# Router logits as a four-unit split-precision PSUM accumulation with block-diagonal weights, token order made natural throughout

A Trainium2 kernel in raw Bass, reviewed for correctness before it was run.

## The reference

~~~python
import numpy as np
import jax
import jax.numpy as jnp
def _softmax(x, axis=-1):
    return jax.nn.softmax(x, axis=axis)
def _gelu(x):
    return jax.nn.gelu(x, approximate=True)
def _silu(x):
    return jax.nn.silu(x)
def _sigmoid(x):
    return jax.nn.sigmoid(x)
def _layernorm(x, axis=-1, eps=1e-05):
    m = jnp.mean(x, axis=axis, keepdims=True)
    v = jnp.var(x, axis=axis, keepdims=True)
    return (x - m) / jnp.sqrt(v + eps)
def _scatter_add(tgt, idx, src, axis=0):
    return tgt.at[idx].add(src)
def _segment_sum(src, seg, n):
    return jax.ops.segment_sum(src, seg, n)
kernel_name = 'mk_adj_ffn_d1_adj_r2_8a59fe'
def setup_inputs(seed: int=0):
    np.random.seed(seed)
    _w = jnp.asarray
    def _rec_inputs():
        import jax
        import jax.numpy as jnp
        _gk = jax.random.key(seed)
        x = 7.22e-05 + 1 * jax.random.normal(jax.random.fold_in(_gk, 1), (8, 2048, 128), jnp.float32)
        _w = (1.0 + jnp.arange(2048, dtype=jnp.float32)) ** (-0.5)
        _w = _w / _w.mean()
        _pij = jnp.clip(0.00390625 * _w[:, None] * _w[None, :], 0.0, 1.0)
        _a = jax.random.uniform(jax.random.fold_in(_gk, 2), (2048, 2048)) < _pij
        _a = jnp.logical_or(_a, jnp.swapaxes(_a, -1, -2))
        _a = jnp.logical_or(_a, jnp.eye(2048, dtype=bool))
        _af = _a.astype(jnp.float32)
        _af = _af * jax.random.uniform(jax.random.fold_in(_gk, 3), (2048, 2048), jnp.float32, 0.05, 0.119748)
        adj = _af
        return (x, adj)
    x, adj = _rec_inputs()
    def _L0_gnn_setup():
        import jax, jax.numpy as jnp
        import numpy as np
        B, N, F_IN, F_OUT = (8, 2048, 128, 128)
        key = jax.random.key(seed)
        k1, k2, k3 = jax.random.split(key, 3)
        H = jax.random.normal(k1, (B, N, F_IN), dtype=jnp.float32)
        W = jax.random.normal(k2, (F_IN, F_OUT), dtype=jnp.float32) * (1.0 / np.sqrt(F_IN))
        A = jax.random.normal(k3, (N, N), dtype=jnp.float32) * (1.414 * np.sqrt(2.0 / (N + N)))
        return {'H': H, 'W': W, 'A': A}
    _L0_gnn_all = _L0_gnn_setup()
    _L0_gnn_in = {k: v for k, v in _L0_gnn_all.items() if k in ('W',)}
    del _L0_gnn_all
    def _L0_ffn_setup():
        import jax, jax.numpy as jnp
        import numpy as np
        NUM_EXPERTS = 8
        TOP_K = 2
        B, S, D = (8, 4096, 128)
        def _moe(tokens, router_w, w1, b1, w2, b2):
            N = tokens.shape[0]
            E = router_w.shape[0]
            logits = tokens.astype(jnp.float32) @ router_w.astype(jnp.float32).T
            probs = jax.nn.softmax(logits, axis=-1)
            rw, re = jax.lax.top_k(probs, TOP_K)
            if TOP_K > 1:
                rw = rw / jnp.maximum(rw.sum(-1, keepdims=True), 1e-12)
            rw = rw.astype(tokens.dtype)
            combine = jnp.zeros((N, E), tokens.dtype).at[jnp.arange(N)[:, None], re].set(rw)
            out = tokens
            for e in range(E):
                h = jax.nn.gelu(tokens @ w1[e] + b1[e], approximate=False)
                y = h @ w2[e] + b2[e]
                out = out + combine[:, e:e + 1] * y
            return out
        key = jax.random.key(seed)
        ks = jax.random.split(key, 4)
        scale = 1.0 / np.sqrt(D).astype(np.float32)
        return {'input_embeddings': jax.random.normal(ks[0], (B, S, D), jnp.float32), 'router_w': jax.random.normal(ks[1], (NUM_EXPERTS, D), jnp.float32) * scale, 'w1': jax.random.normal(ks[2], (NUM_EXPERTS, D, D), jnp.float32) * scale, 'b1': jnp.zeros((NUM_EXPERTS, D), jnp.float32), 'w2': jax.random.normal(ks[3], (NUM_EXPERTS, D, D), jnp.float32) * scale, 'b2': jnp.zeros((NUM_EXPERTS, D), jnp.float32)}
    _L0_ffn_all = _L0_ffn_setup()
    _L0_ffn_in = {k: v for k, v in _L0_ffn_all.items() if k in ('router_w', 'w1', 'b1', 'w2', 'b2')}
    del _L0_ffn_all
    return {'x': x, 'adj': adj, 'L0_gnn_W': _L0_gnn_in['W'], 'L0_ffn_router_w': _L0_ffn_in['router_w'], 'L0_ffn_w1': _L0_ffn_in['w1'], 'L0_ffn_b1': _L0_ffn_in['b1'], 'L0_ffn_w2': _L0_ffn_in['w2'], 'L0_ffn_b2': _L0_ffn_in['b2']}
def reference(x, adj, L0_gnn_W, L0_ffn_router_w, L0_ffn_w1, L0_ffn_b1, L0_ffn_w2, L0_ffn_b2):
    import jax
    import jax.numpy as jnp
    def _L0_gnn_ref(H, W, A):
        import jax, jax.numpy as jnp
        import numpy as np
        B, N, F_IN, F_OUT = (8, 2048, 128, 128)
        HW = jnp.einsum('bnf,fo->bno', H, W)
        A_norm = jax.nn.relu((A + A.T) * 0.5)
        D = jnp.sum(A_norm, axis=1)
        D_safe = jnp.where(D > 0, D, 1.0)
        d_inv_sqrt = jnp.where(D > 0, D_safe ** (-0.5), 0.0)
        DAD = d_inv_sqrt[:, None] * A_norm * d_inv_sqrt[None, :]
        L_norm = jnp.eye(N, dtype=H.dtype) - DAD
        out = jnp.einsum('nm,bmo->bno', L_norm, HW)
        return jax.nn.relu(out)
    def _L0_ffn_ref(input_embeddings, router_w, w1, b1, w2, b2):
        import jax, jax.numpy as jnp
        import numpy as np
        NUM_EXPERTS = 8
        TOP_K = 2
        B, S, D = (8, 4096, 128)
        def _moe(tokens, router_w, w1, b1, w2, b2):
            N = tokens.shape[0]
            E = router_w.shape[0]
            logits = tokens.astype(jnp.float32) @ router_w.astype(jnp.float32).T
            probs = jax.nn.softmax(logits, axis=-1)
            rw, re = jax.lax.top_k(probs, TOP_K)
            if TOP_K > 1:
                rw = rw / jnp.maximum(rw.sum(-1, keepdims=True), 1e-12)
            rw = rw.astype(tokens.dtype)
            combine = jnp.zeros((N, E), tokens.dtype).at[jnp.arange(N)[:, None], re].set(rw)
            out = tokens
            for e in range(E):
                h = jax.nn.gelu(tokens @ w1[e] + b1[e], approximate=False)
                y = h @ w2[e] + b2[e]
                out = out + combine[:, e:e + 1] * y
            return out
        b, s, d = input_embeddings.shape
        tokens = input_embeddings.reshape(b * s, d)
        return _moe(tokens, router_w, w1, b1, w2, b2).reshape(b, s, d)
    x = x + _L0_gnn_ref(_layernorm(x, axis=-1), L0_gnn_W, adj)
    x = x + _L0_ffn_ref(_layernorm(x, axis=-1), L0_ffn_router_w, L0_ffn_w1, L0_ffn_b1, L0_ffn_w2, L0_ffn_b2)
    return x
_drawn_inputs = setup_inputs
def setup_inputs(seed=0):
    import zlib
    import numpy as np
    out = dict(_drawn_inputs(seed))
    spreads = {'L0_ffn_b1': (0.0, 0.354), 'L0_ffn_b2': (0.0, 0.1)}
    factors = {}
    for name, (base, spread) in spreads.items():
        noise = np.random.default_rng([zlib.crc32(name.encode()), seed]).standard_normal(out[name].shape)
        drawn = base * np.exp(spread * noise) if base else spread * noise
        out[name] = jnp.asarray(drawn.astype(out[name].dtype))
    for name, factor in factors.items():
        out[name] = (out[name] * factor).astype(out[name].dtype)
    return out
~~~

## The kernel before

This version passed the check below.

Parts that the change does not touch are left out, as marked.

~~~python
import concourse.bass as bass
from concourse import mybir
from contextlib import ExitStack
FP32 = mybir.dt.float32
FP32R = mybir.dt.float32r
ALU = mybir.AluOpType
ACT = mybir.ActivationFunctionType
AX = mybir.AxisListType
P = 128
class Plan:
    pass
def wait(eng, semaphore, n):
    if not isinstance(n, int) or n > 0:
        eng.wait_ge(semaphore, n)
def block(m, k):
    return 16 * k + m if k < 8 else 16 * m + k - 120
def gnn_moe_kernel(nc, x, adj, gnn_w, router_w, w1, b1, w2, b2, out):
    B, N, D = x.shape
    E = router_w.shape[0]
    MB = N // P
    CW = 512
    Q = CW // P
    U = 2 * MB
    v = Plan()
    v.x, v.adj, v.gnn_w, v.router_w, v.w1, v.b1, v.w2, v.b2, v.out = x, adj, gnn_w, router_w, w1, b1, w2, b2, out
    v.B, v.N, v.D, v.E, v.MB, v.CW, v.Q, v.U = B, N, D, E, MB, CW, Q, U
    v.EPS = 1e-5
    assert D == P and MB == 16 and B == 2 * Q and E == 8
    v.s_dram = nc.dram_tensor("s_scratch", (MB, P, 2, MB, P), FP32, kind="Internal").ap()
    v.z_dram = nc.dram_tensor("z_scratch", (U, P, 2, CW), FP32, kind="Internal").ap()
    v.c_dram = nc.dram_tensor("c_scratch", (U, 3 * E, CW), FP32, kind="Internal").ap()
    v.res_dram = nc.dram_tensor("res_scratch", (U, P, CW), FP32, kind="Internal").ap()
    v.by_tile = lambda t: t.rearrange("p (q g t) -> p q g t", g=4, t=32)
    v.by_group = lambda t: t.rearrange("p (g q t) -> p q g t", g=4, t=32)
    v.x_units = x.rearrange("(h q) (n p) f -> h n p q f", q=Q, p=P)
    v.out_units = out.rearrange("(h q) (n p) f -> h n p q f", q=Q, p=P)
    ctx = ExitStack()
    with ctx:
        limit = nc.sbuf_usable_end
        cursor = [nc.sbuf_base]
        def sb(name, shape, dt, at=None):
            c = cursor if at is None else at
            size = 4
            for n in shape[1:]:
# ... lines 45 to 49 left out
        def sem(name):
            return ctx.enter_context(nc.semaphore(name))
        v.banks = [ctx.enter_context(nc.psum_tensor(f"bank{i}", [P, 512], FP32)) for i in range(8)]
# ... lines 53 to 102 left out
        v.x_rstd = sb("x_rstd", [P, U, Q], FP32, at)
        v.y_scale = sb("y_scale", [P, MB, Q], FP32, at)
        assert at[0] <= limit, at
        late = at[0]
        at = [misc]
        v.x_res = sb("x_res", [P, Q, P], FP32, at)
        v.x1 = sb("x1", [P, Q, P], FP32, at)
        v.z = sb("z", [P, Q, P], FP32, at)
        v.res = sb("res", [P, Q, P], FP32, at)
        v.z_t = sb("z_t", [P, CW], FP32, at)
        v.z_hl = sb("z_hl", [P, 2, CW], FP32R, at)
        v.stats = sb("stats", [P, Q, 6], FP32, at)
        v.mv = sb("mv", [P, Q, 2], FP32, at)
        v.var_eps = sb("var_eps", [P, Q], FP32, at)
        v.rstd = sb("rstd", [P, Q], FP32, at)
        T = v.T = 4 * Q
        v.logits = sb("logits", [P, T, E], FP32, at)
        assert at[0] <= setup_at[0], at
        at = [at[0]]
# ... lines 122 to 156 left out
        R = v.R = 4
# ... lines 158 to 190 left out
def project_program(nc, sem, v):
    Q, CW, MB = v.Q, v.CW, v.MB
# ... lines 193 to 206 left out
    KEPT_RAW = pr.KEPT_RAW = 4
# ... lines 208 to 210 left out
    def place(k):
        return (0, MB - 1 - k) if k < MB else (1, k - MB)
    def slot(k):
        return k % 4 if k < MB else k % 2
    def loads_until(k):
        return 16 * (k // 4 + 1) if k < MB else 16 * (MB // 4 + (k - MB) // 2 + 1)
    def load(sp, k):
# ... lines 218 to 220 left out
        wait(sp, x_mv_done, free)
        sp.dma_start(v.x_raw[slot(k)][:, :, :], v.x_units[h, m]).then_inc(x_in[slot(k)], 16)
    def average_w(pe):
        pe.matmul(ps_p[1][:, 0:P], v.mean_of[:, :], v.gnn_w_sb[:, :], start=True, stop=True).then_inc(w_mean_done, 1)
    def centre_w(dve):
        dve.wait_ge(w_mean_done, 1)
        dve.tensor_tensor(out=v.gnn_w_sb[:, :], in0=v.gnn_w_sb[:, :], in1=ps_p[1][:, 0:P],
                          op=ALU.subtract).then_inc(w_centred, 1)
    def statistics(dve, k):
        raw = v.x_raw[slot(k)]
        dve.wait_ge(x_in[slot(k)], loads_until(k))
        for q in range(Q):
            dve.bn_stats(out=v.x_stats[:, q, :], in_=raw[:, q, :])
# ... lines 234 to 237 left out
        dve.wait_ge(x_mv_done, k + 1)
        dve.tensor_reduce(out=v.x_var[:, k, :], in_=v.x_mv[:, :, 1:3], axis=AX.X, op=ALU.add).then_inc(x_var_done, 1)
    def invert(pool, ks):
        a, b = ks[0], ks[-1] + 1
# ... lines 242 to 245 left out
    def scale_kept(pool, k):
# ... lines 247 to 250 left out
        pool.tensor_tensor(out=hw, in0=hw, in1=v.x_rstd[:, k, :, None].to_broadcast([P, Q, P]),
                           op=ALU.mult).then_inc(hw_scaled, 1)
    def wait_scaled(eng, k):
        eng.wait_ge(hw_scaled, min(k + 1, KEPT_RAW))
        if k >= KEPT_RAW:
            eng.wait_ge(hw_kept, k + 1)
    def scale_by_d(pool, k):
        _, m = place(k)
# ... lines 259 to 261 left out
    def turn_x(pe, k):
        pe.wait_ge(x_in[slot(k)], loads_until(k))
        wait(pe, xt_copied, k)
        for q in range(Q):
            last = pe.transpose(ps_x[:, q * P:(q + 1) * P], v.x_raw[slot(k)][:, q, :], v.ident[:, :])
        last.then_inc(xt_turned, 1)
    def copy_x(act, k):
        act.wait_ge(xt_turned, k + 1)
        wait(act, hw_done, k - 1)
        act.activation(v.x_t[k % 2][:, :], ps_x[:, :], ACT.Copy).then_inc(xt_copied, 1)
    def project(pe, k):
        pe.wait_ge(xt_copied, k + 1)
# ... lines 274 to 285 left out
    def keep(act, k):
        _, m = place(k)
        act.wait_ge(hw_done, k + 1)
        if k < KEPT_RAW:
            act.activation(v.hw0[:, m, :], ps_p[k][:, :], ACT.Copy).then_inc(hw_kept, 1)
        else:
            act.wait_ge(x_rstd_done, k + 1)
# ... lines 293 to 296 left out
    def scale(dve, k):
# ... lines 298 to 304 left out
        dve.tensor_tensor(out=v.y1_whole[m][:, :].rearrange("p (q f) -> p q f", f=P),
                          in0=ps_p[k][:, :].rearrange("p (q f) -> p q f", f=P),
                          in1=v.y_scale[:, m, :, None].to_broadcast([P, Q, P]), op=ALU.mult).then_inc(y1_made, 1)
    def high(act, k):
        _, m = place(k)
        act.wait_ge(y1_made, m + 1)
        act.activation(v.y1[m][:, 0, :], v.y1_whole[m][:, :], ACT.Copy).then_inc(y1_hi_done, 1)
    def low(dve, k):
        _, m = place(k)
        dve.wait_ge(y1_hi_done, m + 1)
        dve.tensor_tensor(out=v.y1[m][:, 1, :], in0=v.y1_whole[m][:, :],
                          in1=v.y1[m][:, 0, :].bitcast(FP32), op=ALU.subtract).then_inc(y1_lo_done, 1)
    pr.load, pr.average_w, pr.centre_w, pr.statistics, pr.invert = load, average_w, centre_w, statistics, invert
    pr.scale_kept, pr.scale_by_d, pr.turn_x, pr.copy_x, pr.project = scale_kept, scale_by_d, turn_x, copy_x, project
    pr.keep, pr.scale, pr.high, pr.low, pr.wait_scaled = keep, scale, high, low, wait_scaled
    return pr
def stage_program(nc, sem, v):
    MB, Q = v.MB, v.Q
# ... lines 323 to 337 left out
    def direct(u):
# ... lines 339 to 341 left out
        return v.s_tri[:, 17 * n - 120:16 * 15 + n - 120 + 1:16, :]
    def diagonal(dve, u):
        n = column(u)
        dve.wait_ge(v.deg_step, v.deg_steps_until(n))
        b = block(n, n)
        dve.scalar_tensor_tensor(out=v.s_tri[:, b, :], in0=v.ident[:, :], scalar=v.deg_neg[:, n:n + 1],
                                 in1=v.s_tri[:, b, :], op0=ALU.mult, op1=ALU.add).then_inc(diag_done, 1)
    def high_direct(act, u):
        n = column(u)
# ... lines 351 to 354 left out
        wait(act, st.stage_out[u % 2], 16 * (u // 2))
        act.activation(v.stage[u % 2][:, 0, n:MB, :], direct(u), ACT.Copy).then_inc(hi_made, 1)
    def low_direct(dve, u):
        n = column(u)
        dve.wait_ge(hi_made, st.ops_before[u] + 1)
        dve.tensor_tensor(out=v.stage[u % 2][:, 1, n:MB, :], in0=direct(u),
                          in1=v.stage[u % 2][:, 0, n:MB, :].bitcast(FP32), op=ALU.subtract).then_inc(lo_made, 1)
    def turn_group(pe, u, g):
        n, G = column(u), st.groups_before[u] + g
# ... lines 364 to 369 left out
    def high_group(act, u, g):
# ... lines 371 to 373 left out
        act.activation(v.stage[u % 2][:, 0, a:b, :].rearrange("p m f -> p (m f)"), ps_t[G % 2][:, 0:(b - a) * P],
                       ACT.Copy).then_inc(hi_made, 1)
    def low_group(dve, u, g):
        n, G = column(u), st.groups_before[u] + g
        a, b = Q * g, min(Q * g + Q, n)
        dve.wait_ge(hi_made, ops_with[G])
        dve.tensor_tensor(out=v.stage[u % 2][:, 1, a:b, :].rearrange("p m f -> p (m f)"),
                          in0=ps_t[G % 2][:, 0:(b - a) * P],
                          in1=v.stage[u % 2][:, 0, a:b, :].rearrange("p m f -> p (m f)").bitcast(FP32),
                          op=ALU.subtract).then_inc(lo_made, 1)
    st.n_groups, st.diagonal, st.high_direct, st.low_direct = n_groups, diagonal, high_direct, low_direct
    st.turn_group, st.high_group, st.low_group = turn_group, high_group, low_group
    return st
def setup_stage(nc, sem, v):
    E, MB, CW, Q, N = v.E, v.MB, v.CW, v.Q, v.N
# ... lines 389 to 405 left out
    ROWS = list(range(MB - 1, -1, -1))
    SET = [r % 3 if r < 8 else 3 + (r - 8) % 6 for r in range(MB)]
    HALVES = [(2, 0), (2, 1), (0, 0), (0, 1), (1, 0), (1, 1)]
    FREED_BY = [None, None, None, 0, 1, 2, 3, 4, 5, 5, 6, 6, 7, 7, 8, 9]
    low = low + [v.low[i][:, h * N // 2:(h + 1) * N // 2] for i, h in HALVES]
    up = up + [v.up[i][:, h * MB // 2:h * MB // 2 + MB // 2 - 1, :] for i, h in HALVES]
    PARTS = [(8, 16), (3, 8), (0, 3)]
    STEPS = 5
    LAST = 5
    EARLY_AT = ((15, 14), (13, 12))
    EARLY = 4
    SECOND_AT = (7, 5, 3, 0)
    JOBS = [2, 2, 2, 2, 1, 1, 1, 1, 1, 1, 1, 1, 0, 0, 0, 0]
# ... lines 419 to 492 left out
    def scalar(act):
        act.dma_start(v.gnn_w_sb[:, :], v.gnn_w).then_inc(small_in, 16)
        with nc.allow_non_contiguous_dma(reason="small transposed constants"):
            act.dma_start(v.rwt_sb[:, :], v.router_w.rearrange("e d -> d e")).then_inc(small_in, 16)
            act.dma_start(v.b1_sb[:, :], v.b1.rearrange("e h -> h e")).then_inc(small_in, 16)
        def relu(r, j, g):
# ... lines 499 to 592 left out
    def vector(dve):
        dve.memset(v.deg_low[:, :, :], 0.0).then_inc(zeroed, 1)
        dve.memset(v.x_mv[:, :, 2:3], v.EPS).then_inc(zeroed, 1)
        dve.wait_ge(zeroed, 2)
        def add(r, j, g):
            n = first_group[r] + g
            s = SET[r]
            dve.wait_ge(turned, n + 1)
            a, b = Q * g, min(Q * g + Q, j + 1)
            dve.tensor_tensor(out=row_part(j, a, b),
                              in0=ps_a[n % 3][:, 0:(b - a) * P].rearrange("p (a f) -> p a f", f=P),
                              in1=low[s][:, a * P:b * P].rearrange("p (a f) -> p a f", f=P),
                              op=ALU.add).then_inc(summed, 1)
        def degrees(p):
            a, b = PARTS[p]
            first = STEPS * p
            dve.wait_ge(relued, until_row(a))
            dve.tensor_reduce(out=v.deg_row[:, a:b], in_=v.deg_low[:, a:b, :], axis=AX.X, op=ALU.add).then_inc(deg_step, 1)
            dve.wait_ge(deg_step, first + 1)
            dve.wait_ge(col_done, MB - a)
            dve.tensor_tensor(out=v.deg_raw[:, a:b], in0=ps_d[p][:, a:b], in1=v.deg_row[:, a:b], op=ALU.add).then_inc(deg_step, 1)
            dve.wait_ge(deg_step, first + 2)
            dve.tensor_scalar(v.deg_none[:, a:b], v.deg_raw[:, a:b], 0.0, None, ALU.is_le).then_inc(deg_step, 1)
            dve.wait_ge(deg_step, first + 3)
            dve.scalar_tensor_tensor(out=v.deg_safe[:, a:b], in0=v.deg_raw[:, a:b], scalar=0.5, in1=v.deg_none[:, a:b],
                                     op0=ALU.mult, op1=ALU.add).then_inc(deg_step, 1)
            dve.wait_ge(deg_step, first + 4)
            dve.tensor_scalar(v.deg_neg[:, a:b], v.deg_safe[:, a:b], -2.0, None, ALU.mult).then_inc(deg_step, 1)
        def outward():
            dve.wait_ge(d_ready, len(PARTS))
            dve.tensor_scalar(v.d_out[:, :], v.d_inv[:, :], -0.5, None, ALU.mult).then_inc(d_out_made, 1)
        def y_low(m):
            dve.wait_ge(y_hi_done, MB - m)
            dve.scalar_tensor_tensor(out=v.y0_lo[:, m, :], in0=v.hw0[:, m, :], scalar=v.d_inv[:, m:m + 1],
                                     in1=v.y0_hi[:, m, :].bitcast(FP32), op0=ALU.mult,
                                     op1=ALU.subtract).then_inc(y_lo_done, 1)
        pr.centre_w(dve)
        for r, j in enumerate(ROWS):
# ... lines 631 to 662 left out
def graph_stage(nc, sem, v):
    B, E, MB, CW, Q, U, T = v.B, v.E, v.MB, v.CW, v.Q, v.U, v.T
# ... lines 665 to 669 left out
    evicted = sem("evicted")
    x_res_in = sem("x_res_in")
    x1_done = sem("x1_done")
    mv_done = sem("mv_done")
    var_done = sem("var_done")
    rstd_done = sem("rstd_done")
    z_done = sem("z_done")
    res_done = sem("res_done")
    zt_done = sem("zt_done")
    z_t_done = sem("z_t_done")
    z_hi_done = sem("z_hi_done")
    z_lo_done = sem("z_lo_done")
    logits_done = sem("logits_done")
    logits_copied = sem("logits_copied")
    route_step = sem("route_step")
    shift_done = sem("shift_done")
    exp_done = sem("exp_done")
    gate_done = sem("gate_done")
    gate_turned = sem("gate_turned")
    pad_made = sem("pad_made")
    res_out = [sem(f"res_out{h}") for h in range(2)]
    z_out = [sem(f"z_out{h}") for h in range(2)]
    gate_out = [sem(f"gate_out{h}") for h in range(2)]
    gate_last = sem("gate_last")
    v.acc_done = acc_done
    v.half_stores = [[(res_out[h], 16 * MB), (z_out[h], 16 * MB), (gate_out[h], 16 * MB - 64 * h)]
                     for h in range(2)]
    v.half_stores[1].append((gate_last, 64))
    STEPS_A, STEPS_B = 11, 6
    STEPS = STEPS_A + STEPS_B
    def half(u):
        return u // MB
    def node_block(u):
        return MB - 1 - u if u < MB else u - MB
    def unit(u):
        return MB * half(u) + node_block(u)
    def jobs(u):
        return [MB + 2 * (u - 8), MB + 2 * (u - 8) + 1] if 8 <= u < MB else []
    def slot(u):
        return 3 - u % 4 if u < MB else u % 4
    def store_gates(eng, batch):
        eng.wait_ge(gate_turned, batch + 1)
        w = min(unit(4 * batch), unit(4 * batch + 3))
        rows = v.c_dram[w:w + 4].rearrange("w e (g c) -> g e w c", g=4)
        for g in range(4):
            eng.dma_start(rows[g], v.gate_x[32 * g:32 * g + 3 * E, :, :].rearrange(
                "e (w q) t -> e w (q t)", q=Q)).then_inc(gate_last if batch == U // 4 - 1 else gate_out[half(4 * batch)], 16)
    def landed(eng, sems, u):
        if u > MB:
            eng.wait_ge(sems[1], 16 * (u - MB))
        elif u > 0:
            eng.wait_ge(sems[0], 16 * u)
    def sync(sp):
        def store_stage(u):
            sp.wait_ge(st.lo_made, st.ops_before[u + 1])
            sp.dma_start(v.s_dram[node_block(u)], v.stage[u % 2][:, :, :, :].bitcast(FP32)).then_inc(st.stage_out[u % 2], 16)
# ... lines 726 to 732 left out
        def load_x(u):
            wait(sp, x1_done, u)
            sp.dma_start(v.x_res[:, :, :], v.x_units[half(u), node_block(u)]).then_inc(x_res_in, 16)
        def store_unit(u):
            sp.wait_ge(res_done, u + 1)
            sp.dma_start(v.res_dram[unit(u)], v.res[:, :, :].rearrange("p q f -> p (q f)")).then_inc(res_out[half(u)], 16)
            sp.wait_ge(z_hi_done, u + 1)
            sp.wait_ge(z_lo_done, u + 1)
            sp.dma_start(v.z_dram[unit(u)], v.z_hl[:, :, :].bitcast(FP32)).then_inc(z_out[half(u)], 16)
        v.store_unit, v.store_gates = store_unit, store_gates
        sp.wait_ge(v.summed, v.all_groups)
        for u in range(U):
# ... lines 745 to 754 left out
            if u == MB + 7:
                v.place_b2_low(sp)
            if u >= 7 and u % 4 == 3:
                store_gates(sp, (u - 7) // 4)
            if u == U - 2:
                v.load_first(sp)
            if u:
                store_unit(u - 1)
    def tensor(pe):
        def turn_z(u):
            pe.wait_ge(z_done, u + 1)
            wait(pe, z_t_done, u)
            for q in range(Q):
                last = pe.transpose(ps_z[:, q * P:(q + 1) * P], v.z[:, q, :], ident[:, :])
            last.then_inc(zt_done, 1)
        def route(u):
            pe.wait_ge(z_t_done, u + 1)
            wait(pe, logits_copied, u)
            for q in range(Q):
                last = pe.matmul(ps_r[:, q * E:(q + 1) * E], v.z_t[:, q * P:(q + 1) * P], v.rwt_sb[:, :],
                                 start=True, stop=True)
            last.then_inc(logits_done, 1)
        def between(u, i):
            ks = jobs(u)
            groups = range(st.n_groups(u + 1)) if u + 1 < MB else range(0)
            if i == 2:
                if ks:
                    pr.turn_x(pe, ks[0])
                for g in groups[0:2] if u else ():
                    st.turn_group(pe, u + 1, g)
            if u == 0 and i in (4, 7, 11, 14):
                st.turn_group(pe, 1, (4, 7, 11, 14).index(i))
            if ks and i == 6:
                pr.project(pe, ks[0])
                pr.turn_x(pe, ks[1])
            if ks and i == 9:
                pr.project(pe, ks[1])
            if i == 12:
                if u:
                    turn_z(u - 1)
                for g in groups[2:4] if u else ():
                    st.turn_group(pe, u + 1, g)
            if u and i == 15:
                route(u - 1)
        pe.wait_ge(v.relued, v.all_groups)
        for u in range(U):
            h = half(u)
            if h == 0:
                s = u % 2
                pe.wait_ge(st.lo_made, st.ops_before[u + 1])
                order = range(MB - 1, -1, -1)
            else:
                s = (u + 1) % 2
                if node_block(u) >= 2:
# ... lines 809 to 812 left out
            for i, m in enumerate(order):
                if u == 0:
                    pe.wait_ge(v.y_lo_done, MB - m)
                if u == MB:
                    pe.wait_ge(pr.y1_lo_done, m + 1)
                y_hi, y_lo = (v.y0_hi[:, m, :], v.y0_lo[:, m, :]) if h == 0 else (v.y1[m][:, 0, :], v.y1[m][:, 1, :])
                s_hi, s_lo = v.stage[s][:, 0, m, :], v.stage[s][:, 1, m, :]
                pe.matmul(out[:, :], s_hi, y_hi, start=(i == 0), stop=False)
                pe.matmul(out[:, :], s_hi, y_lo, start=False, stop=False)
                last = pe.matmul(out[:, :], s_lo, y_hi, start=False, stop=(i == MB - 1))
                if i == MB - 1:
                    last.then_inc(acc_done, 1)
                between(u, i + 1)
        v.tail_tensor = {7: [(turn_z, U - 1)], 10: [(route, U - 1)]}
    def scalar(act):
        def evict(u):
            act.wait_ge(acc_done, u + 1)
            wait(act, res_done, u)
            n = node_block(u)
            act.activation(v.x1[:, :, :].rearrange("p q f -> p (q f)"), acc[u % 2][:, :], ACT.Relu,
                           scale=v.d_out[:, n:n + 1]).then_inc(evicted, 1)
        def copy_z(u):
            act.wait_ge(zt_done, u + 1)
            wait(act, logits_done, u)
            wait(act, z_lo_done, u)
            act.activation(v.z_t[:, :], ps_z[:, :], ACT.Copy).then_inc(z_t_done, 1)
            landed(act, z_out, u)
            act.wait_ge(z_t_done, u + 1)
            act.activation(v.by_group(v.z_hl[:, 0, :]), v.by_tile(v.z_t[:, :]), ACT.Copy).then_inc(z_hi_done, 1)
        def exps(batch):
            act.wait_ge(shift_done, batch + 1)
            act.activation(v.expo[:, :, :], v.shifted[:, :, :], ACT.Exp).then_inc(exp_done, 1)
        def store_last(u):
            act.wait_ge(res_done, u + 1)
            act.dma_start(v.res_dram[unit(u)], v.res[:, :, :].rearrange("p q f -> p (q f)")).then_inc(res_out[1], 16)
            act.wait_ge(z_hi_done, u + 1)
            act.wait_ge(z_lo_done, u + 1)
            act.dma_start(v.z_dram[unit(u)], v.z_hl[:, :, :].bitcast(FP32)).then_inc(z_out[1], 16)
        act.wait_ge(v.d_out_made, 1)
        for u in range(U):
            ahead = u + 1 < MB
            ks = jobs(u)
            if u:
                evict(u - 1)
            if ahead and u:
                st.high_direct(act, u + 1)
            for g in range(4):
                if ks and g < 2:
# ... lines 861 to 873 left out
    def gpsimd(pool):
        def finish_unit(u):
# ... lines 876 to 879 left out
            wait(pool, zt_done, u)
            for q in range(Q):
                last = pool.tensor_scalar(v.z[:, q, :], v.x1[:, q, :], v.mv[:, q, 0:1], v.rstd[:, q:q + 1],
                                          ALU.subtract, ALU.mult)
            last.then_inc(z_done, 1)
            pool.wait_ge(z_done, u + 1)
            landed(pool, res_out, u)
            pool.tensor_tensor(out=v.res[:, :, :], in0=v.x1[:, :, :], in1=v.z[:, :, :], op=ALU.add).then_inc(res_done, 1)
        pool.wait_ge(v.summed, v.all_groups)
        pool.memset(v.gate_parts[:, :, 3 * E:], 0.0).then_inc(pad_made, 1)
        for u in range(U):
            if u:
                finish_unit(u - 1)
            if jobs(u + 1):
                pr.invert(pool, jobs(u + 1))
                for k in jobs(u + 1):
                    pr.scale_by_d(pool, k)
            if u == MB + 4:
                pool.wait_ge(acc_done, MB)
# ... lines 899 to 902 left out
    def vector(dve):
        def mid(u):
            dve.wait_ge(evicted, u + 1)
            dve.wait_ge(x_res_in, 16 * (u + 1))
            dve.tensor_tensor(out=v.x1[:, :, :], in0=v.x1[:, :, :], in1=v.x_res[:, :, :], op=ALU.add).then_inc(x1_done, 1)
            dve.wait_ge(x1_done, u + 1)
            for q in range(Q):
                dve.bn_stats(out=v.stats[:, q, :], in_=v.x1[:, q, :])
            dve.drain()
            wait(dve, z_done, u)
            for q in range(Q):
                last = dve.bn_aggr(out=v.mv[:, q, :], in_=v.stats[:, q, :])
            last.then_inc(mv_done, 1)
            dve.wait_ge(mv_done, u + 1)
            dve.tensor_scalar(v.var_eps[:, :], v.mv[:, :, 1], v.EPS, None, ALU.add).then_inc(var_done, 1)
        def z_low(u):
            dve.wait_ge(z_hi_done, u + 1)
            dve.tensor_tensor(out=v.by_group(v.z_hl[:, 1, :]), in0=v.by_tile(v.z_t[:, :]),
                              in1=v.by_group(v.z_hl[:, 0, :].bitcast(FP32)), op=ALU.subtract).then_inc(z_lo_done, 1)
        def copy_logits(u):
            dve.wait_ge(logits_done, u + 1)
            dve.tensor_copy(v.logits[:, Q * slot(u):Q * slot(u) + Q, :].rearrange("p q e -> p (q e)"),
                            ps_r[:, 0:Q * E]).then_inc(logits_copied, 1)
        def spread(t):
            return t[:, :, None].to_broadcast([P, T, E])
        choices = ((v.logits, v.is_1st), (v.others, v.is_2nd))
        def largest(batch, n):
            values, k = choices[n][0], STEPS * batch + 6 * n
            if n == 0:
                dve.wait_ge(logits_copied, 4 * batch + 4)
            dve.tensor_reduce(out=v.top[:, :], in_=values[:, :, :], axis=AX.X, op=ALU.max).then_inc(route_step, 1)
            dve.wait_ge(route_step, k + 1)
            if n == 0:
                wait(dve, exp_done, batch)
                dve.tensor_tensor(out=v.shifted[:, :, :], in0=values[:, :, :], in1=spread(v.top),
                                  op=ALU.subtract).then_inc(shift_done, 1)
            dve.tensor_tensor(out=v.same[:, :, :], in0=values[:, :, :], in1=spread(v.top),
                              op=ALU.is_equal).then_inc(route_step, 1)
        def first_of(batch, n):
            (values, chosen), k = choices[n], STEPS * batch + 6 * n
            dve.wait_ge(route_step, k + 2)
# ... lines 944 to 951 left out
            if n == 0:
                dve.scalar_tensor_tensor(out=v.others[:, :, :], in0=chosen[:, :, :], scalar=-3.0e38, in1=values[:, :, :],
                                         op0=ALU.mult, op1=ALU.add).then_inc(route_step, 1)
                dve.wait_ge(route_step, k + 6)
        def add_picked(batch):
            first = STEPS * batch + STEPS_A
            dve.tensor_tensor(out=v.same[:, :, :], in0=v.is_1st[:, :, :], in1=v.is_2nd[:, :, :],
                              op=ALU.add).then_inc(route_step, 1)
            dve.wait_ge(exp_done, batch + 1)
            dve.tensor_reduce(out=v.sum_all[:, :], in_=v.expo[:, :, :], axis=AX.X, op=ALU.add)
# ... lines 962 to 964 left out
            dve.wait_ge(route_step, first + 2)
            dve.tensor_reduce(out=v.sum_top[:, :], in_=v.picked[:, :, :], axis=AX.X, op=ALU.add).then_inc(route_step, 1)
        def weigh(batch):
            first = STEPS * batch + STEPS_A
            dve.wait_ge(route_step, first + 3)
            dve.scalar_tensor_tensor(out=v.guarded[:, :], in0=v.sum_all[:, :], scalar=1e-12, in1=v.sum_top[:, :],
                                     op0=ALU.mult, op1=ALU.max).then_inc(route_step, 1)
            dve.wait_ge(route_step, first + 4)
            dve.reciprocal(v.inv_top[:, :], v.guarded[:, :]).then_inc(route_step, 1)
            dve.wait_ge(route_step, first + 5)
            wait(dve, gate_turned, batch)
            dve.tensor_tensor(out=v.gate_parts[:, :, 0:E], in0=v.picked[:, :, :], in1=spread(v.inv_top),
                              op=ALU.mult).then_inc(route_step, 1)
        def split_gate(batch):
            gate, high, low = (v.gate_parts[:, :, i * E:(i + 1) * E] for i in range(3))
            dve.wait_ge(route_step, STEPS * batch + STEPS)
            dve.tensor_copy(high.bitcast(FP32R), gate)
            dve.drain()
            dve.tensor_tensor(out=low.bitcast(FP32R), in0=gate, in1=high, op=ALU.subtract).then_inc(gate_done, 1)
        def turn_gates(batch):
            dve.wait_ge(gate_done, batch + 1)
            dve.wait_ge(pad_made, 1)
            if batch > 4:
                dve.wait_ge(gate_out[1], 64 * (batch - 4))
            else:
                wait(dve, gate_out[0], 64 * batch)
            dve.transpose(v.gate_x[:, :, :].rearrange("p t c -> p (t c)"),
                          v.gate_parts[:, :, :].rearrange("p t c -> p (t c)")).then_inc(gate_turned, 1)
        def pick(batch):
            for n in range(2):
                largest(batch, n)
                first_of(batch, n)
        def share(batch):
            add_picked(batch)
            weigh(batch)
            split_gate(batch)
            turn_gates(batch)
        for u in range(U):
            ahead = u + 1 < MB
            ks = jobs(u)
            if u:
                mid(u - 1)
            if ahead and u:
                st.low_direct(dve, u + 1)
            for g in range(4):
                if u and ahead and g < st.n_groups(u + 1):
                    st.low_group(dve, u + 1, g)
                if ks and g < 2:
# ... lines 1013 to 1015 left out
                if g == 1 and u >= 5 and u % 4 == 1:
                    pick((u - 5) // 4)
                if g == 1 and u >= 6 and u % 4 == 2:
                    share((u - 6) // 4)
            for k in jobs(u + 1):
                pr.statistics(dve, k)
            if u + 2 < MB:
                st.diagonal(dve, u + 2)
            if u:
                z_low(u - 1)
                copy_logits(u - 1)
        mid(U - 1)
        v.tail_vector = {9: [(z_low, U - 1)], 11: [(copy_logits, U - 1)], 15: [(largest, 7, 0)], 19: [(first_of, 7, 0)],
                         23: [(largest, 7, 1)], 27: [(first_of, 7, 1)], 31: [(add_picked, 7)], 35: [(weigh, 7)],
                         39: [(split_gate, 7)], 43: [(turn_gates, 7)]}
    stage = Plan()
    stage.sync, stage.gpsimd, stage.tensor, stage.scalar, stage.vector = sync, gpsimd, tensor, scalar, vector
    return stage
def graph_tail(parts, t):
    for part, *of in parts.get(t, []):
        part(*of)
def expert_stage(nc, sem, v):
    E, MB, CW, Q, U, R = v.E, v.MB, v.CW, v.Q, v.U, v.R
# ... lines 1039 to 1041 left out
    LAG = 3
    KNOWN = 6
# ... lines 1044 to 1068 left out
    def weights_high(act):
        for i, high in enumerate((v.w1_hi, v.w2_hi)):
            act.wait_ge(weights_in[i], 16)
            act.activation(high[:, :, :], v.w_raw[:, i, :, :], ACT.Copy).then_inc(w_hi_made, 1)
        act.wait_ge(b2_in, 32)
        act.wait_ge(zero_made, 3)
        act.activation(v.b2_parts[0:2 * E, :], v.b2_raw[:, :], ACT.Copy).then_inc(w_hi_made, 1)
    def zero_rows(pool):
        for rows in (v.b2_parts, v.c_parts[0], v.c_parts[1]):
            pool.memset(rows[:, :].bitcast(FP32), 0.0).then_inc(zero_made, 1)
    def weights_low(pool):
        for i, (high, low) in enumerate(((v.w1_hi, v.w1_lo), (v.w2_hi, v.w2_lo))):
            pool.wait_ge(w_hi_made, i + 1)
            pool.tensor_tensor(out=low[:, :, :], in0=v.w_raw[:, i, :, :], in1=high[:, :, :].bitcast(FP32),
                               op=ALU.subtract).then_inc(w_lo_made, 1)
        pool.wait_ge(w_hi_made, 3)
        pool.tensor_tensor(out=v.b2_lo[:, :], in0=v.b2_raw[0:E, :], in1=v.b2_parts[0:E, :].bitcast(FP32),
                           op=ALU.subtract).then_inc(w_lo_made, 1)
    def place_b2_low(sp):
        sp.wait_ge(w_lo_made, 3)
        sp.dma_start(v.b2_parts[2 * E:3 * E, :].bitcast(FP32), v.b2_lo[:, :].bitcast(FP32)).then_inc(b2_placed, 16)
    v.load_weights, v.weights_high, v.weights_low, v.place_b2_low = load_weights, weights_high, weights_low, place_b2_low
    v.zero_rows = zero_rows
    def over_units(eng, body):
        for u in range(KNOWN):
            body(u // 2, u % 2, u)
# ... lines 1095 to 1097 left out
    def load_unit(sp, h, s, u):
# ... lines 1099 to 1104 left out
        for half in range(2):
            first = half * E // 2
            wait(sp, gated_done, E * (u - 2) + first + E // 2 if not known else 0)
            sp.dma_start(v.c_all[s][:, first:first + E // 2, :],
                         unit_gates[:, first:first + E // 2, :].rearrange(
                             "a e n -> (a e) n").partition_broadcast(P)).then_inc(c_all_in[2 * s + half], 16)
            if half == 0:
                wait(sp, h_done, E * u - E)
# ... lines 1113 to 1149 left out
    def tensor(pe):
        def up_product(s, u, e):
# ... lines 1152 to 1157 left out
            pe.matmul(ps_h[k][:, :], v.w1_hi[:, e, :], v.z_e[s][:, 1, :], start=False, stop=False)
            pe.matmul(ps_h[k][:, :], v.w1_lo[:, e, :], v.z_e[s][:, 0, :], start=False, stop=True).then_inc(h_done, 1)
        def down_product(s, u, e):
            t = E * u + e
            if e == 0:
                wait(pe, ot_copied, u - 1)
                pe.wait_ge(c_in[s], 16 * u + (32 - 16 * s))
                pe.matmul(ps_o[s][:, :], v.b2_parts[:, :], v.c_parts[s][:, :], start=True, stop=False)
# ... lines 1166 to 1169 left out
            pe.wait_ge(lo_done, t + 1)
            pe.matmul(ps_o[s][:, :], v.w2_hi[:, e, :], lo[:, :], start=False, stop=(e == E - 1)).then_inc(o_done, 1)
        def turn_out(u):
            pe.wait_ge(ot_copied, u + 1)
            wait(pe, fin_done, u)
            for q in range(Q):
# ... lines 1176 to 1196 left out
    def scalar(act):
# ... lines 1198 to 1202 left out
                           bias=v.b1_sb[:, e:e + 1]).then_inc(gelu_done, 1)
        def high(u, e):
            t = E * u + e
            act.wait_ge(gated_done, t + 1)
            wait(act, o_done, t - R + 1)
            act.activation(v.g_hi[e % R][:, :], v.gated[e % R][:, :], ACT.Copy).then_inc(hi_done, 1)
        def copy_out(u, s):
            act.wait_ge(o_done, E * u + E)
            wait(act, o_turned, u)
            act.activation(v.by_tile(v.o_t[:, :]), v.by_group(ps_o[s][:, :]), ACT.Copy).then_inc(ot_copied, 1)
        def body(h, s, u):
            known = isinstance(u, int)
            for e in range(E):
                gelu(u, e)
                if e >= 1:
                    high(u, e - 1)
                elif not (known and u == 0):
                    high(u - 1, E - 1)
                if e == 3 and not (known and u == 0):
# ... lines 1222 to 1227 left out
    def vector(dve):
# ... lines 1229 to 1236 left out
        def low(u, e):
            dve.wait_ge(hi_done, E * u + e + 1)
            dve.tensor_tensor(out=v.g_lo[e % R][:, :], in0=v.gated[e % R][:, :],
                              in1=v.g_hi[e % R][:, :].bitcast(FP32), op=ALU.subtract).then_inc(lo_done, 1)
        def finish(u, s):
            dve.wait_ge(o_turned, u + 1)
            dve.wait_ge(r_in[s], 8 * u + (16 - 8 * s))
            wait(dve, stored[s], 8 * u - 8 * s)
            dve.tensor_tensor(out=v.fin[s][:, :], in0=ps_t[:, :], in1=v.r_e[s][:, :], op=ALU.add).then_inc(fin_done, 1)
        def body(h, s, u):
            known = isinstance(u, int)
# ... lines 1248 to 1263 left out
_INS = ["x", "adj", "L0_gnn_W", "L0_ffn_router_w", "L0_ffn_w1", "L0_ffn_b1", "L0_ffn_w2", "L0_ffn_b2"]
def kernel(**inputs):
# ... lines 1266 to 1270 left out
    for name in _INS:
        a = np.ascontiguousarray(inputs[name])
        arrays[f"in_{name}"] = a
        args.append(nc.dram_tensor(f"in_{name}", a.shape, mybir.dt.from_np(a.dtype), kind="ExternalInput").ap())
    args.append(nc.dram_tensor("out", inputs["x"].shape, FP32, kind="ExternalOutput").ap())
# ... lines 1276 to 1279 left out
~~~

## The change

The router product moves from per-unit fp32 matmuls on a transposed copy of z to fp32r matmuls on the high/low halves of z that are stored anyway. The router's high part and remainder sit at columns 32i of the i-th stationary matrix, so four units accumulate into separate 32-row bands of one PSUM bank. One 32x32-block vector transpose then gives logits for a whole batch. With tokens in natural order, the `by_tile`/`by_group` permutations, the `z_t` buffer and the pad memset disappear.

~~~diff
--- before.py
+++ after.py
@@ -29,10 +29,8 @@
     v.s_dram = nc.dram_tensor("s_scratch", (MB, P, 2, MB, P), FP32, kind="Internal").ap()
     v.z_dram = nc.dram_tensor("z_scratch", (U, P, 2, CW), FP32, kind="Internal").ap()
     v.c_dram = nc.dram_tensor("c_scratch", (U, 3 * E, CW), FP32, kind="Internal").ap()
     v.res_dram = nc.dram_tensor("res_scratch", (U, P, CW), FP32, kind="Internal").ap()
-    v.by_tile = lambda t: t.rearrange("p (q g t) -> p q g t", g=4, t=32)
-    v.by_group = lambda t: t.rearrange("p (g q t) -> p q g t", g=4, t=32)
     v.x_units = x.rearrange("(h q) (n p) f -> h n p q f", q=Q, p=P)
     v.out_units = out.rearrange("(h q) (n p) f -> h n p q f", q=Q, p=P)
     ctx = ExitStack()
     with ctx:
@@ -108,9 +106,9 @@
         v.x_res = sb("x_res", [P, Q, P], FP32, at)
         v.x1 = sb("x1", [P, Q, P], FP32, at)
         v.z = sb("z", [P, Q, P], FP32, at)
         v.res = sb("res", [P, Q, P], FP32, at)
-        v.z_t = sb("z_t", [P, CW], FP32, at)
+        v.router = sb("router", [P, 5, P], FP32R, at)
         v.z_hl = sb("z_hl", [P, 2, CW], FP32R, at)
         v.stats = sb("stats", [P, Q, 6], FP32, at)
         v.mv = sb("mv", [P, Q, 2], FP32, at)
         v.var_eps = sb("var_eps", [P, Q], FP32, at)
@@ -675,19 +673,21 @@
     rstd_done = sem("rstd_done")
     z_done = sem("z_done")
     res_done = sem("res_done")
     zt_done = sem("zt_done")
-    z_t_done = sem("z_t_done")
     z_hi_done = sem("z_hi_done")
     z_lo_done = sem("z_lo_done")
+    router_zeroed = sem("router_zeroed")
+    router_hi = sem("router_hi")
+    router_lo = sem("router_lo")
     logits_done = sem("logits_done")
-    logits_copied = sem("logits_copied")
+    logits_turned = sem("logits_turned")
+    logits_added = sem("logits_added")
     route_step = sem("route_step")
     shift_done = sem("shift_done")
     exp_done = sem("exp_done")
     gate_done = sem("gate_done")
     gate_turned = sem("gate_turned")
-    pad_made = sem("pad_made")
     res_out = [sem(f"res_out{h}") for h in range(2)]
     z_out = [sem(f"z_out{h}") for h in range(2)]
     gate_out = [sem(f"gate_out{h}") for h in range(2)]
     gate_last = sem("gate_last")
@@ -704,17 +704,16 @@
     def unit(u):
         return MB * half(u) + node_block(u)
     def jobs(u):
         return [MB + 2 * (u - 8), MB + 2 * (u - 8) + 1] if 8 <= u < MB else []
-    def slot(u):
-        return 3 - u % 4 if u < MB else u % 4
     def store_gates(eng, batch):
         eng.wait_ge(gate_turned, batch + 1)
-        w = min(unit(4 * batch), unit(4 * batch + 3))
-        rows = v.c_dram[w:w + 4].rearrange("w e (g c) -> g e w c", g=4)
-        for g in range(4):
-            eng.dma_start(rows[g], v.gate_x[32 * g:32 * g + 3 * E, :, :].rearrange(
-                "e (w q) t -> e w (q t)", q=Q)).then_inc(gate_last if batch == U // 4 - 1 else gate_out[half(4 * batch)], 16)
+        for i in range(4):
+            eng.dma_start(v.c_dram[unit(4 * batch + i)],
+                          v.gate_x[32 * i:32 * i + 3 * E, :, :].rearrange("e t c -> e (t c)")).then_inc(
+                              gate_last if batch == U // 4 - 1 else gate_out[half(4 * batch)], 16)
+    diagonal = v.router[:, :, :].rearrange("p i c -> p (i c)").rearrange("p (i c) -> p i c", c=P + 32)
+    each_router, each_rest = diagonal[:, :, 0:E], diagonal[:, :, E:2 * E]
     def landed(eng, sems, u):
         if u > MB:
             eng.wait_ge(sems[1], 16 * (u - MB))
         elif u > 0:
@@ -762,19 +761,24 @@
                 store_unit(u - 1)
     def tensor(pe):
         def turn_z(u):
             pe.wait_ge(z_done, u + 1)
-            wait(pe, z_t_done, u)
+            wait(pe, z_lo_done, u)
             for q in range(Q):
                 last = pe.transpose(ps_z[:, q * P:(q + 1) * P], v.z[:, q, :], ident[:, :])
             last.then_inc(zt_done, 1)
         def route(u):
-            pe.wait_ge(z_t_done, u + 1)
-            wait(pe, logits_copied, u)
-            for q in range(Q):
-                last = pe.matmul(ps_r[:, q * E:(q + 1) * E], v.z_t[:, q * P:(q + 1) * P], v.rwt_sb[:, :],
-                                 start=True, stop=True)
-            last.then_inc(logits_done, 1)
+            i = u % 4
+            pe.wait_ge(z_hi_done, u + 1)
+            pe.wait_ge(z_lo_done, u + 1)
+            if u == 0:
+                pe.wait_ge(router_hi, 1)
+                pe.wait_ge(router_lo, 1)
+            if i == 0:
+                wait(pe, logits_turned, u // 4)
+            pe.matmul(ps_r[:, :], v.router[:, i, :], v.z_hl[:, 0, :], start=(i == 0), stop=False)
+            pe.matmul(ps_r[:, :], v.router[:, i, :], v.z_hl[:, 1, :], start=False, stop=(i == 3)).then_inc(logits_done, 1)
+        ROUTE_AT = 4
         def between(u, i):
             ks = jobs(u)
             groups = range(st.n_groups(u + 1)) if u + 1 < MB else range(0)
             if i == 2:
@@ -793,10 +797,10 @@
                 if u:
                     turn_z(u - 1)
                 for g in groups[2:4] if u else ():
                     st.turn_group(pe, u + 1, g)
-            if u and i == 15:
-                route(u - 1)
+            if u > 1 and i == ROUTE_AT:
+                route(u - 2)
         pe.wait_ge(v.relued, v.all_groups)
         for u in range(U):
             h = half(u)
             if h == 0:
@@ -822,9 +826,10 @@
                 last = pe.matmul(out[:, :], s_lo, y_hi, start=False, stop=(i == MB - 1))
                 if i == MB - 1:
                     last.then_inc(acc_done, 1)
                 between(u, i + 1)
-        v.tail_tensor = {7: [(turn_z, U - 1)], 10: [(route, U - 1)]}
+        route(U - 2)
+        v.tail_tensor = {7: [(turn_z, U - 1)], 11: [(route, U - 1)]}
     def scalar(act):
         def evict(u):
             act.wait_ge(acc_done, u + 1)
             wait(act, res_done, u)
@@ -833,13 +838,10 @@
                            scale=v.d_out[:, n:n + 1]).then_inc(evicted, 1)
         def copy_z(u):
             act.wait_ge(zt_done, u + 1)
             wait(act, logits_done, u)
-            wait(act, z_lo_done, u)
-            act.activation(v.z_t[:, :], ps_z[:, :], ACT.Copy).then_inc(z_t_done, 1)
             landed(act, z_out, u)
-            act.wait_ge(z_t_done, u + 1)
-            act.activation(v.by_group(v.z_hl[:, 0, :]), v.by_tile(v.z_t[:, :]), ACT.Copy).then_inc(z_hi_done, 1)
+            act.activation(v.z_hl[:, 0, :], ps_z[:, :], ACT.Copy).then_inc(z_hi_done, 1)
         def exps(batch):
             act.wait_ge(shift_done, batch + 1)
             act.activation(v.expo[:, :, :], v.shifted[:, :, :], ACT.Exp).then_inc(exp_done, 1)
         def store_last(u):
@@ -847,8 +849,10 @@
             act.dma_start(v.res_dram[unit(u)], v.res[:, :, :].rearrange("p q f -> p (q f)")).then_inc(res_out[1], 16)
             act.wait_ge(z_hi_done, u + 1)
             act.wait_ge(z_lo_done, u + 1)
             act.dma_start(v.z_dram[unit(u)], v.z_hl[:, :, :].bitcast(FP32)).then_inc(z_out[1], 16)
+        act.wait_ge(router_zeroed, 1)
+        act.activation(each_router, v.rwt_sb[:, None, :].to_broadcast([P, 4, E]), ACT.Copy).then_inc(router_hi, 1)
         act.wait_ge(v.d_out_made, 1)
         for u in range(U):
             ahead = u + 1 < MB
             ks = jobs(u)
@@ -885,9 +889,9 @@
             pool.wait_ge(z_done, u + 1)
             landed(pool, res_out, u)
             pool.tensor_tensor(out=v.res[:, :, :], in0=v.x1[:, :, :], in1=v.z[:, :, :], op=ALU.add).then_inc(res_done, 1)
         pool.wait_ge(v.summed, v.all_groups)
-        pool.memset(v.gate_parts[:, :, 3 * E:], 0.0).then_inc(pad_made, 1)
+        pool.memset(v.router[:, :, :].bitcast(FP32), 0.0).then_inc(router_zeroed, 1)
         for u in range(U):
             if u:
                 finish_unit(u - 1)
             if jobs(u + 1):
@@ -916,21 +920,24 @@
             dve.wait_ge(mv_done, u + 1)
             dve.tensor_scalar(v.var_eps[:, :], v.mv[:, :, 1], v.EPS, None, ALU.add).then_inc(var_done, 1)
         def z_low(u):
             dve.wait_ge(z_hi_done, u + 1)
-            dve.tensor_tensor(out=v.by_group(v.z_hl[:, 1, :]), in0=v.by_tile(v.z_t[:, :]),
-                              in1=v.by_group(v.z_hl[:, 0, :].bitcast(FP32)), op=ALU.subtract).then_inc(z_lo_done, 1)
-        def copy_logits(u):
-            dve.wait_ge(logits_done, u + 1)
-            dve.tensor_copy(v.logits[:, Q * slot(u):Q * slot(u) + Q, :].rearrange("p q e -> p (q e)"),
-                            ps_r[:, 0:Q * E]).then_inc(logits_copied, 1)
+            dve.tensor_tensor(out=v.z_hl[:, 1, :], in0=ps_z[:, :], in1=v.z_hl[:, 0, :].bitcast(FP32),
+                              op=ALU.subtract).then_inc(z_lo_done, 1)
+        def turn_logits(batch):
+            dve.wait_ge(logits_done, 4 * batch + 4)
+            wait(dve, gate_turned, batch)
+            dve.transpose(v.gate_parts[:, :, :].rearrange("p t c -> p (t c)"), ps_r[:, :]).then_inc(logits_turned, 1)
+            dve.wait_ge(logits_turned, batch + 1)
+            dve.tensor_tensor(out=v.logits[:, :, :], in0=v.gate_parts[:, :, 0:E], in1=v.gate_parts[:, :, E:2 * E],
+                              op=ALU.add).then_inc(logits_added, 1)
         def spread(t):
             return t[:, :, None].to_broadcast([P, T, E])
         choices = ((v.logits, v.is_1st), (v.others, v.is_2nd))
         def largest(batch, n):
             values, k = choices[n][0], STEPS * batch + 6 * n
             if n == 0:
-                dve.wait_ge(logits_copied, 4 * batch + 4)
+                dve.wait_ge(logits_added, batch + 1)
             dve.tensor_reduce(out=v.top[:, :], in_=values[:, :, :], axis=AX.X, op=ALU.max).then_inc(route_step, 1)
             dve.wait_ge(route_step, k + 1)
             if n == 0:
                 wait(dve, exp_done, batch)
@@ -971,9 +978,8 @@
                                      op0=ALU.mult, op1=ALU.max).then_inc(route_step, 1)
             dve.wait_ge(route_step, first + 4)
             dve.reciprocal(v.inv_top[:, :], v.guarded[:, :]).then_inc(route_step, 1)
             dve.wait_ge(route_step, first + 5)
-            wait(dve, gate_turned, batch)
             dve.tensor_tensor(out=v.gate_parts[:, :, 0:E], in0=v.picked[:, :, :], in1=spread(v.inv_top),
                               op=ALU.mult).then_inc(route_step, 1)
         def split_gate(batch):
             gate, high, low = (v.gate_parts[:, :, i * E:(i + 1) * E] for i in range(3))
@@ -982,24 +988,27 @@
             dve.drain()
             dve.tensor_tensor(out=low.bitcast(FP32R), in0=gate, in1=high, op=ALU.subtract).then_inc(gate_done, 1)
         def turn_gates(batch):
             dve.wait_ge(gate_done, batch + 1)
-            dve.wait_ge(pad_made, 1)
             if batch > 4:
                 dve.wait_ge(gate_out[1], 64 * (batch - 4))
             else:
                 wait(dve, gate_out[0], 64 * batch)
             dve.transpose(v.gate_x[:, :, :].rearrange("p t c -> p (t c)"),
                           v.gate_parts[:, :, :].rearrange("p t c -> p (t c)")).then_inc(gate_turned, 1)
         def pick(batch):
+            turn_logits(batch)
             for n in range(2):
                 largest(batch, n)
                 first_of(batch, n)
         def share(batch):
             add_picked(batch)
             weigh(batch)
             split_gate(batch)
             turn_gates(batch)
+        dve.wait_ge(router_hi, 1)
+        dve.tensor_tensor(out=each_rest, in0=v.rwt_sb[:, None, :].to_broadcast([P, 4, E]), in1=each_router.bitcast(FP32),
+                          op=ALU.subtract).then_inc(router_lo, 1)
         for u in range(U):
             ahead = u + 1 < MB
             ks = jobs(u)
             if u:
@@ -1022,11 +1031,10 @@
             if u + 2 < MB:
                 st.diagonal(dve, u + 2)
             if u:
                 z_low(u - 1)
-                copy_logits(u - 1)
         mid(U - 1)
-        v.tail_vector = {9: [(z_low, U - 1)], 11: [(copy_logits, U - 1)], 15: [(largest, 7, 0)], 19: [(first_of, 7, 0)],
+        v.tail_vector = {9: [(z_low, U - 1)], 14: [(turn_logits, 7)], 15: [(largest, 7, 0)], 19: [(first_of, 7, 0)],
                          23: [(largest, 7, 1)], 27: [(first_of, 7, 1)], 31: [(add_picked, 7)], 35: [(weigh, 7)],
                          39: [(split_gate, 7)], 43: [(turn_gates, 7)]}
     stage = Plan()
     stage.sync, stage.gpsimd, stage.tensor, stage.scalar, stage.vector = sync, gpsimd, tensor, scalar, vector
@@ -1208,9 +1216,9 @@
             act.activation(v.g_hi[e % R][:, :], v.gated[e % R][:, :], ACT.Copy).then_inc(hi_done, 1)
         def copy_out(u, s):
             act.wait_ge(o_done, E * u + E)
             wait(act, o_turned, u)
-            act.activation(v.by_tile(v.o_t[:, :]), v.by_group(ps_o[s][:, :]), ACT.Copy).then_inc(ot_copied, 1)
+            act.activation(v.o_t[:, :], ps_o[s][:, :], ACT.Copy).then_inc(ot_copied, 1)
         def body(h, s, u):
             known = isinstance(u, int)
             for e in range(E):
                 gelu(u, e)
~~~

## The check

The check is the build for the chip, then a run in the instruction-level simulator with its race detector on. The run must end, and the outputs must be finite and agree with the reference within bounds. The ways it can end:

A. it passes
B. a data race: two accesses to the same memory (SBUF, PSUM or DRAM) that nothing orders, a PSUM bank conflict among them
C. a semaphore race: a wait that different increments can meet, or an increment or clear that is not ordered with a wait and can change what the wait sees
D. deadlock or hang: instructions wait on each other for ever, whether the build finds the cycle, the simulator stops, or the run times out
E. NaN or inf turns up in an output or on the way
F. wrong values: finite, but they differ from the reference by more than the check allows
G. a read of memory that was never written or still holds another tile's data, or an access out of bounds
H. the build refuses the kernel: no space, an operand or instruction that the hardware rules do not allow, or a check of the builder such as low-precision accumulation
I. the chip stops the program with an error

## The review, before the run

**Router layout.** `diagonal` views 640 elements as 4 x 160, so entry (i, e) is at 160i+e = 128i+32i+e. That is column 32i+e of `router[:, i, :]`, with the remainder at 32i+8+e. The pool memset covers all five blocks, so unused columns are zero. Chain: `router_zeroed` → ACT → `router_hi` → DVE → `router_lo`. `route(0)` waits on both of the last two.

**`rwt_sb` readers.** ACT and DVE now read it. ACT reaches it after pool's wait on `v.summed`. DVE's adds follow `centre_w`, which follows PE's use of `gnn_w_sb`, loaded on the same `small_in`. This holds if the hidden PE wait counts all three loads, which the old `route` also needed.

**`ps_r`.** `start=(i == 0)` clears the bank once per batch; the next seven matmuls accumulate. The Trainium skill's PSUM page says such a clear covers the whole bank on the quadrants written, so only one start per batch is right. `turn_logits(b)` waits `logits_done >= 4b+4`, at one increment per unit. `route(4b+4)` waits `logits_turned >= b+1`. All 128 x 512 elements are written before the transpose.

**`ps_z`.** ACT reads it first, then DVE after `z_hi_done`. `turn_z(u)` waits `z_lo_done >= u`, which covers both readers.

**`z_hl`.** `copy_z(u)` waits `logits_done >= u`. `route(u-1)` itself waited `z_lo_done >= u`, so the dropped direct wait is implied. The store is covered by `landed`.

**`gate_parts`.** The transpose waits `gate_turned >= batch`. The add waits `logits_turned`, and `largest` waits `logits_added`, before `weigh` overwrites columns 0:8. Columns 24:32 receive zeros from the router's empty columns, so dropping the pad memset is safe.

**Indices.** The transpose gives `gate_parts[32i+r, t, c] = ps_r[32i+c, 32t+r]`, which is unit i, token 32t+r. The second transpose restores `gate_x[32i+c, t, r]`, stored to `c_dram[unit(4*batch+i)]` in token order. `z_hl`, `res` and `o_t` are now natural too.

**Store counts.** There are still four DMAs per batch: 256 on `gate_out[0]`, 192 on `gate_out[1]`, 64 on `gate_last`. These match `half_stores`.

**Deadlock.** At u=5 DVE's `pick(0)` needs `route(3)`, on PE in unit 5 at i=4. That needs z of unit 3, made in iteration 4, and turned groups that DVE finishes before `pick`. PE's `route(4)` in unit 6 needs only DVE iteration 5. At u=9, `route(7)` at i=4 precedes the projections at i=6 and 9. At the end, `route(30)` follows the loop; PE step 11 needs `z_low` at DVE step 9, and DVE step 14 needs PE step 11. No cycle.

**Numerics.** The hidden-axis products are (r_hi + r_rest)(z_hi + z_lo), all four terms, so close to fp32. A top-2 flip is improbable.

**Operands.** `z_low` has one PSUM input. The moving width is 512, one bank. The fp32 zero memset of an fp32r tile matches `zero_rows`.

**Least trusted place: hidden allocation.** `router` takes 2560 bytes where `z_t` took 2048, so `assert at[0] <= setup_at[0]` must have 512 bytes to spare. The buffer is also written earlier than `z_t` was, right after `v.summed`. `load_x` writes `x_res` in the same region after the same wait. The old pad memset of `gate_parts` also came after it, which suggests the region is free by then. The last batch now holds `ps_r` until DVE step 14 instead of 11, and `ps_z` gains a DVE reader at step 9. That matters only if an expert-stage bank aliases them. No expert wait in view named `logits_copied` or `z_t_done`, so separate banks are likely.

Chances: A 79%, B 7%, C 1%, D 2%, E 1%, F 3%, G 1%, H 5%, I 1%.

Forecast: A

## The result

The version passed the check. It also gave the right result on a Trainium2 chip.

## Why

The version passed the check and gave the right result on a Trainium2 chip. No earlier try and no run with a part left out is shown, so the reasons below come from the code, and every slip named is not run.

**One accumulation over four units.** `route` uses `start=(i == 0)` with `i = u % 4`, and the stop falls on the second matmul at `i == 3`. Each stationary matrix `v.router[:, i, :]` has 128 columns, zero outside its own band 32i to 32i+15. Every matmul therefore writes all 128 rows of `ps_r`, and writes (at the start) or adds zero in the other units' bands. A `start=True` in every unit would have overwritten the earlier three bands with zeros. The zeros come from `pool.memset(v.router[:, :, :].bitcast(FP32), 0.0)`, ordered through `router_zeroed`, `router_hi` and `router_lo`.

**Band placement.** The `diagonal` view splits 640 elements per partition into 4 rows of `P + 32` = 160. Element 160i + e is column 32i + e of matrix i. A pitch of 128 would have put all four routers in columns 0 to 15, and the units would have summed into one band.

**Reuse of `ps_r`.** `turn_logits(batch)` waits for `logits_done >= 4 * batch + 4`, with one increment per unit. The next batch's first product runs `wait(pe, logits_turned, u // 4)`. It keeps PE from clearing and overwriting the bank while the vector engine transposes it. The same order also follows from the `z_lo_done` wait in that `route`: `z_low(4b+4)` stands after `pick(b)` in DVE's trip 4b+5, and `turn_logits` waits for its own transpose before it goes on.

**Order between PE and DVE.** In DVE's trip u = 5, `pick(0)` waits for `route(3)`. PE issues `route(3)` in its own trip 5 at i = 4, after the two `turn_group` calls at i = 2. DVE has by then run `mid(4)`, the direct part, and groups 0 and 1 of unit 6. The values `route(3)` needs, `z_hi_done` and `z_lo_done` at 4, follow from `z_low(3)` in DVE's trip 4. So the waiter stands after everything the holder needs in the visible code. There is no spare trip: a `route` delayed by one more unit, with `pick` left where it is, would come later than the trip in which DVE waits. Whether that would close a cycle is not settled here.

**`z_hl` and `ps_z`.** `copy_z(u)` dropped its wait on `z_lo_done`, but keeps `wait(act, logits_done, u)`. `route(u-1)` itself waited for `z_lo_done >= u`, so the order is carried through. `z_low` now reads `ps_z`, and `turn_z` accordingly changed its wait from `z_t_done` to `z_lo_done`. A wait on `z_hi_done` alone would not have covered the vector engine's read; the order would then have rested on a longer path through `z_done`, since the pool reads `v.mv` of `mid(u)`, which stands after `z_low(u-1)` on DVE. The pool's waits on that path are among the lines left out.

**`gate_parts`.** The buffer now takes the turned logits first and the gates later. The guard `wait(dve, gate_turned, batch)` moved from `weigh` to `turn_logits`, ahead of the earlier write. The transpose also fills columns 24 to 31 with zeros, which replaces the pad memset.

**Token order.** The first block transpose puts unit i, token 32t+r, at partition 32i+r, group t. The second reverses it, and each unit is stored to `v.c_dram[unit(4 * batch + i)]`. `z_hl` and `o_t` lost their permutations in the same change. Keeping the permutation in `copy_out` alone, with its helpers, would have scrambled tokens.

**Not settled by the text.** The 512 extra bytes of `router`, the sharing of its region with setup buffers, and which banks the expert stage holds during the tail depend on lines left out. The clean run shows they worked, not by what margin.

## On a chip

A simulator pass may leave open the chip's own rounding in the fp32r products. Two engines meeting in one PSUM bank and quadrant, which by the PSUM page of the Trainium skill raises an error and can give wrong data, is among the things the check's race detector looks for. Here the chip run gave the right result, so neither did visible harm; about the size of the fp32r rounding nothing is shown.

## The review in hindsight

The forecast was right. The deciding step was the trip count under "Deadlock": it placed `route(3)` in PE's trip 5 at i = 4, against `pick(0)` in DVE's trip 5, and checked what `route(3)` itself needs. The "Indices" paragraph, which starts from `gate_parts[32i+r, t, c] = ps_r[32i+c, 32t+r]`, dealt with the token-order risk, since it follows both transposes and the store.

There is one real gap. The operand paragraph checks `z_low`, the moving width and the memset, but not `dve.transpose(..., ps_r[:, :])`. The earlier gate transpose read SBUF; this one reads PSUM, which is a new operand form for that instruction. The build accepted it.

The "least trusted place" was a fair choice, because the `setup_at` assertion and the bank assignments cannot be worked out from the printed lines. The run closed it without revealing the slack.

## What to carry to other kernels

When several units share one PSUM accumulation, check that only the first matmul of the group starts it and that the stationary matrix is truly zero outside its own band; by the PSUM page of the Trainium skill, a start clears the written-bits of the whole bank on the quadrants written. When a wait is removed, look for another wait that implies it, and when a reader moves to a different buffer, check that the next writer waits for that reader, directly or through a chain that can be named. When a product is issued later while its consumer stays, count both in the same trip and list what the producer, and the instructions ahead of it on its engine, wait for. A change of token order must be followed through every transpose and store.
